# A change to a kernel

A Trainium2 kernel in raw Bass. Each change is traced through the code before it is run; then its result is given, and at the end why.

## The inputs

From the reference program:

~~~python
kernel_name = 'mk_gnn_preln_d1_gnn_r8_f166b4'
_drawn_inputs = setup_inputs
def setup_inputs(seed: int=0):
    np.random.seed(seed)
    _w = jnp.asarray
    def _rec_inputs():
        import jax
        import jax.numpy as jnp
        _gk = jax.random.key(seed)
        x = -0.000202 + 1 * jax.random.normal(jax.random.fold_in(_gk, 1), (12500, 64), jnp.float32)
        src = jax.random.randint(jax.random.fold_in(_gk, 2), (400000,), 0, 12500, jnp.int32)
        dst = jnp.minimum((12500 * jax.random.uniform(jax.random.fold_in(_gk, 3), (400000,)) ** 2.0).astype(jnp.int32), 99999)
        _o = jnp.argsort(dst, stable=True)
        src = src[_o]
        dst = dst[_o]
        edge_attr_16 = 0.000283511 + 1.00007 * jax.random.normal(jax.random.fold_in(_gk, 11), (400000, 16), jnp.float32)
        return (x, src, dst, edge_attr_16)
    x, src, dst, edge_attr_16 = _rec_inputs()
    def _L0_gnn_setup():
        import jax, jax.numpy as jnp
        import numpy as np
        N_NODES = 12500
        N_EDGES = 150000
        HIDDEN = 64
        EDGE_DIM = 16
        LN_EPS = 1e-06
        key = jax.random.key(seed)
        ks = jax.random.split(key, 10)
        node_features = jax.random.normal(ks[0], (N_NODES, HIDDEN), dtype=jnp.float32)
        edge_index = jax.random.randint(ks[1], (2, N_EDGES), 0, N_NODES, dtype=jnp.int64)
        edge_features = jax.random.normal(ks[2], (N_EDGES, EDGE_DIM), dtype=jnp.float32)
        s1 = 1.0 / np.sqrt(HIDDEN + EDGE_DIM)
        W1 = jax.random.normal(ks[3], (HIDDEN + EDGE_DIM, HIDDEN), dtype=jnp.float32) * s1
        b1 = jnp.zeros((HIDDEN,), dtype=jnp.float32)
        s2 = 1.0 / np.sqrt(HIDDEN)
        W2 = jax.random.normal(ks[4], (HIDDEN, HIDDEN), dtype=jnp.float32) * s2
        b2 = jnp.zeros((HIDDEN,), dtype=jnp.float32)
        s3 = 1.0 / np.sqrt(2 * HIDDEN)
        W3 = jax.random.normal(ks[5], (2 * HIDDEN, HIDDEN), dtype=jnp.float32) * s3
        b3 = jnp.zeros((HIDDEN,), dtype=jnp.float32)
        ln_scale = jnp.ones((HIDDEN,), dtype=jnp.float32)
        ln_bias = jnp.zeros((HIDDEN,), dtype=jnp.float32)
        return {'node_features': node_features, 'edge_features': edge_features, 'edge_index': edge_index, 'W1': W1, 'b1': b1, 'W2': W2, 'b2': b2, 'W3': W3, 'b3': b3, 'ln_scale': ln_scale, 'ln_bias': ln_bias}
    _L0_gnn_all = _L0_gnn_setup()
    _L0_gnn_in = {k: v for k, v in _L0_gnn_all.items() if k in ('W1', 'b1', 'W2', 'b2', 'W3', 'b3', 'ln_scale', 'ln_bias')}
    del _L0_gnn_all
    return {'x': x, 'src': src, 'dst': dst, 'edge_attr_16': edge_attr_16, 'L0_gnn_W1': _L0_gnn_in['W1'], 'L0_gnn_b1': _L0_gnn_in['b1'], 'L0_gnn_W2': _L0_gnn_in['W2'], 'L0_gnn_b2': _L0_gnn_in['b2'], 'L0_gnn_W3': _L0_gnn_in['W3'], 'L0_gnn_b3': _L0_gnn_in['b3'], 'L0_gnn_ln_scale': _L0_gnn_in['ln_scale'], 'L0_gnn_ln_bias': _L0_gnn_in['ln_bias']}
def setup_inputs(seed=0):
    import zlib
    import numpy as np
    out = dict(_drawn_inputs(seed))
    spreads = {'L0_gnn_b1': (0.0, 0.1),
     'L0_gnn_b2': (0.0, 0.1),
     'L0_gnn_b3': (0.0, 0.773),
     'L0_gnn_ln_scale': (1.0, 0.2),
     'L0_gnn_ln_bias': (0.0, 0.1)}
    factors = {}
    for name, (base, spread) in spreads.items():
        noise = np.random.default_rng([zlib.crc32(name.encode()), seed]).standard_normal(out[name].shape)
        drawn = base * np.exp(spread * noise) if base else spread * noise
        out[name] = jnp.asarray(drawn.astype(out[name].dtype))
    for name, factor in factors.items():
        out[name] = (out[name] * factor).astype(out[name].dtype)
    return out
~~~

## The kernel

This version passes the check below. Parts that the changes do not touch are left out, as marked.

~~~python
from contextlib import ExitStack
import concourse.bass as bass
from concourse import mybir
F32 = mybir.dt.float32
I32 = mybir.dt.int32
BF16 = mybir.dt.bfloat16
ALU = mybir.AluOpType
ACT = mybir.ActivationFunctionType
AX = mybir.AxisListType
P = 128
T = 5
SLOTS = 5
RAW = 10
W = 64
NP = 125
MAIN_P = 120
PAIRS = 5
UNIT = 10
UNITS = 2
UPDS = 3
BANK = 512
G = 8
A1 = 13
HALVES = [(0, 7), (7, 13)]
TURN = 2
LN1_EPS = 1e-5
LN2_EPS = 1e-6
def gnn_layer(nc, x, src_t, side_t, side_row, dst_t, edge_t, side_edge_t, w1, b1, w2_t, b2, w3, b3, ln_scale, ln_bias, out):
    N, H = x.shape
    MAINS, KE, _ = edge_t.shape
    SIDES = side_edge_t.shape[0]
    NCH = MAINS + SIDES
    D = KE // T
    NT = NCH * T
    MIX = SLOTS + 1
    STEPS = 2 * SLOTS
    SUPER = STEPS + 1
    DENSE = SIDES - RAW
    S = DENSE - 1
    PRE0 = MIX * RAW
    PRE = MAINS - SLOTS * RAW - STEPS * S
    SUPER0 = PRE0 + PRE
    MAIN0 = SLOTS * RAW + PRE
    FINAL = NCH - 1
    LANE = A1 * G
    PADDED = P * LANE
    PIECES = 3
    NJ = N // NP
    BJ = 2 * PAIRS
    NB = NJ // BJ
    FJ = UNIT * UNITS
    FB = NJ // FJ
    Q = max(d for d in range(1, P + 1) if NCH % d == 0)
    QS = NCH // Q
    SHIFT = W.bit_length() - 1
    assert SUPER0 + SUPER * S == FINAL and PRE >= STEPS and PRE % 2 == 0 and RAW == NB and NJ % (2 * BJ) == 0 and NJ % FJ == 0
    assert QS <= 8 and NCH <= 2 * BANK and PADDED >= N and G * H == BANK and HALVES[-1][1] == A1
    table = nc.dram_tensor("table", (PADDED, H), F32, kind="Internal").ap()
    q_dram = nc.dram_tensor("q_dram", (NP, NJ * H), F32, kind="Internal").ap()
    hT_dram = nc.dram_tensor("hT_dram", (P, NB * PAIRS * NP), F32, kind="Internal").ap()
# ... lines 61 to 63 left out
    PAD = (PADDED - N) * H // H
# ... lines 65 to 67 left out
    with ExitStack() as ctx:
        def sb(name, shape, dt=F32):
            return ctx.enter_context(nc.sbuf_tensor(name, shape, dt))
        def sem(name):
            return ctx.enter_context(nc.semaphore(name))
# ... lines 73 to 75 left out
        LANES = A1 * PIECES * G * H // 2
        lanes = region[:, 0:LANES].bitcast(BF16).rearrange("p (a c n) -> p a c n", a=A1, c=PIECES)
        at = LANES
        lane_hot = []
        for lo, hi in HALVES:
            words = (hi - lo) * P // 2
            lane_hot.append(region[:, at:at + words].bitcast(BF16).rearrange("p (a e) -> p a e", e=P))
            at += words
# ... lines 84 to 110 left out
        ident = sb("ident", [P, P])
        iota = sb("iota", [P, W])
        ones = sb("ones", [1, P])
        src_all = sb("src_all", [P, (MAINS + SLOTS) * T], I32)
# ... lines 115 to 143 left out
        mask = sb("mask", [P, T, G])
        lane_key = sb("lane_key", [P, A1])
        width = sb("width", [P, 1])
        big = sb("big", [P, RAW * T * H // 2 + NCH])
        agg_in = sums[:, 0:N].rearrange("k (p j) -> k j p", p=NP)
        raw_sq = big[:, 0:RAW * T * H // 2]
        zero_row = big[0:1, RAW * T * H // 2:RAW * T * H // 2 + NCH]
        raw_h = h_blk[:, 0, 0:T * H]
        q_blk = h_blk[0:NP, 1, :]
        y_blk = [raw[0:NP, 0:FJ * H], raw[0:NP, FJ * H:2 * FJ * H], big[0:NP, 0:FJ * H],
                 h_blk[0:NP].rearrange("p s n -> p (s n)"), region[0:NP, 0:FJ * H]]
        RAW_PAIRS = [(q, min(2 * H, (T - 2 * q) * H)) for q in range((T + 1) // 2)]
        psum = ctx.enter_context(nc.psum_tensor("psum", [P, 8 * BANK], F32))
        def bank(b, n=1):
            return psum[:, b * BANK:(b + n) * BANK]
        ps_hT = [bank(2 * s, 2).rearrange("p (i n) -> p i n", n=P) for s in range(2)]
        ps_out = [bank(4 + 2 * s, 2) for s in range(2)]
        ps_base = bank(2, 2)
        ps_lo = bank(4, 2).rearrange("p (i n) -> p i n", n=P)
        ps_hi = bank(6, 2).rearrange("p (i n) -> p i n", n=P)
        ps_edge = [bank(0), bank(5), bank(6)]
        ps_seg = bank(1)
        ps_q = bank(2, 2)
        ps_rawT = bank(3)[:, P:BANK]
        ps_wagg = bank(1)
        ps_dense = [bank(4), bank(7), bank(4), bank(7), bank(2)]
        ps_upd = [bank(2 + 2 * u, 2) for u in range(UPDS)]
        x_landed = [sem(f"x_landed{s}") for s in range(FB)]
        w_landed, dst_landed, src_landed = sem("w_landed"), sem("dst_landed"), sem("src_landed")
        first_src_landed, raw_landed = sem("first_src_landed"), sem("raw_landed")
        table_stored, r_stored, q_stored = sem("table_stored"), sem("r_stored"), sem("q_stored")
        hT_saved = [sem(f"hT_saved{s}") for s in range(2)]
        pad_zero, pad_stored = sem("pad_zero"), sem("pad_stored")
        q_back, last_q_back = sem("q_back"), sem("last_q_back")
        stage_landed, high_ready, rest_ready, middle_ready, lane_ready = (
            sem("stage_landed"), sem("high_ready"), sem("rest_ready"), sem("middle_ready"), sem("lane_ready"))
        key_landed = [sem(f"key_landed{s}") for s in range(2)]
        key_ready = [sem(f"key_ready{s}") for s in range(2)]
        low_ready, mask_ready = sem("low_ready"), sem("mask_ready")
        lane_hot_ready, burst_done, picked_ready, dense_ready, dense_z_ready = (
            sem("lane_hot_ready"), sem("burst_done"), sem("picked_ready"), sem("dense_ready"), sem("dense_z_ready"))
        edge_landed = [sem(f"edge_landed{s}") for s in range(MIX)]
        rows_landed = [sem(f"rows_landed{s}") for s in range(SLOTS)]
        ranges_landed, out_stored = sem("ranges_landed"), sem("out_stored")
        filled, consts, w_step, w_scaled = sem("filled"), sem("consts"), sem("w_step"), sem("w_scaled")
        summed, averaged, centred, squared, var_ready, std_ready, rstd_ready = (
            sem("summed"), sem("averaged"), sem("centred"), sem("squared"), sem("var_ready"), sem("std_ready"),
            sem("rstd_ready"))
        h_ready, r_ready = sem("h_ready"), sem("r_ready")
        turned, turned_copied, node_out, t_copied = (
            sem("turned"), sem("turned_copied"), sem("node_out"), sem("t_copied"))
        hT_back, q_out, q_ready = sem("hT_back"), sem("q_out"), sem("q_ready")
        wagg_ready, wagg_copied = sem("wagg_ready"), sem("wagg_copied")
        ends_ready, ends_turned, range_step, base_spread, tables_ready = (
            sem("ends_ready"), sem("ends_turned"), sem("range_step"), sem("base_spread"), sem("tables_ready"))
        idx_ready, u_ready, z_ready, msg_ready = sem("idx_ready"), sem("u_ready"), sem("z_ready"), sem("msg_ready")
        sums_zero = sem("sums_zero")
        hot_ready, rel_moved, seg_ready, sums_added, sums_whole = (
            sem("hot_ready"), sem("rel_moved"), sem("seg_ready"), sem("sums_added"), sem("sums_whole"))
        raw_summed, raw_averaged, raw_centred, raw_squared, raw_var_ready, raw_std_ready, raw_rstd_ready = (
            sem("raw_summed"), sem("raw_averaged"), sem("raw_centred"), sem("raw_squared"), sem("raw_var_ready"),
            sem("raw_std_ready"), sem("raw_rstd_ready"))
        raw_h_ready, raw_turned, raw_copied, raw_z_ready = (
            sem("raw_h_ready"), sem("raw_turned"), sem("raw_copied"), sem("raw_z_ready"))
        upd_ready, y_ready, y_squared, var2_ready, std2_ready, rstd2_ready = (
            sem("upd_ready"), sem("y_ready"), sem("y_squared"), sem("var2_ready"),
            sem("std2_ready"), sem("rstd2_ready"))
        normed, shifted, gelu_ready = sem("normed"), sem("shifted"), sem("gelu_ready")
        weights = [(w3a[0:H, :], w3[0:H, :]), (w3a[H:2 * H, :], w3[0:H, :]), (w3b[:], w3[H:2 * H, :]),
                   (w2b[:, 0:H], w2_t), (w2b[:, H:H + 1], b2.rearrange("(k a) -> k a", a=1)),
                   (w1_pair[0:H, 0:H], w1[0:H, :]), (w1_pair[H:2 * H, H:2 * H], w1[0:H, :]),
                   (w_edge[KE:KE + 1, :].rearrange("a (t h) -> a t h", t=T),
                    b1.rearrange("(a t h) -> a t h", a=1, t=1).broadcast_to([1, T, H]))]
        for t in range(T):
            weights.append((w_edge[t * D:(t + 1) * D, t * H:(t + 1) * H], w1[H:H + D, :]))
        for tile, vec in ((b3_row, b3), (scale_row, ln_scale), (bias_row, ln_bias)):
            weights.append((tile[:], vec.rearrange("(a h) -> a h", a=1).broadcast_to([NP, H])))
        W_LANDED = 16 * len(weights)
        def block_cols(b):
            return bass.ds(b * (BJ * H), BJ * H)
        def saved_cols(b):
            return bass.ds(b * (PAIRS * NP), PAIRS * NP)
        def flat_hT(s):
            return hT[:, s, :, :].rearrange("p i n -> p (i n)")
        def final_cols(i):
            return bass.ds(i * (FJ * H), FJ * H)
        def over_h(vec, n, parts_n=NP):
            return vec.rearrange("p (j a) -> p j a", a=1).broadcast_to([parts_n, n, H])
        def over_j(row, n):
            return row.rearrange("p (a h) -> p a h", a=1).broadcast_to([NP, n, H])
        def by_node(cols):
            return cols.rearrange("p (j h) -> p j h", h=H)
        squares_at = (sq[:], h_blk[0:NP].rearrange("p s n -> p (s n)"))
        def mixed_chunk(i, k):
            return i * MIX + k
        def super_chunk(s, p):
            return s * SUPER + SUPER0 + p
        def super_main(s, d):
            return s * STEPS + MAIN0 + d
        def ring(n):
            return n % SLOTS
        def step_at(p):
            return None if p == TURN else p - (p > TURN)
        def super_place(p):
            return 2 if p == SUPER - 1 else p % 2
        def wait_for(engine, semaphore, value):
            if not isinstance(value, int) or value > 0:
                engine.wait_ge(semaphore, value)
        KEY_PARTS = [(0, (T - 1) * P), ((T - 1) * P, T * P)]
        def place(k):
            return 2 if k == SLOTS - 1 else k % 2
        BUILDS = A1 // 2
        def group_cols(g, n):
            return bass.ds(g * (G * H), n * G * H)
        FIRST_SRC = RAW * T
        block = ctx.enter_context(nc.Block())
        @block.sync
        def _(sp):
            def load_edges(n, k):
                sp.dma_start(edge[0:KE, k, :], edge_t[n]).then_inc(edge_landed[k], 16)
            def load_side_edges(m):
                sp.dma_start(edge[0:KE, SLOTS, :], side_edge_t[m]).then_inc(edge_landed[SLOTS], 16)
            sp.dma_start(side_all[:, 0:FIRST_SRC], side_t[:, 0:FIRST_SRC]).then_inc(first_src_landed, 16)
            for g in range(FB):
                for lo, hi in parts:
                    sp.dma_start(xr[lo:hi, final_cols(g)], x_v[lo:hi, final_cols(g)]).then_inc(x_landed[g], 16)
            sp.wait_ge(filled, 3)
            for tile, source in weights:
# ... lines 272 to 278 left out
            with sp.Fori(0, NB // 2) as i:
                for s in range(2):
# ... lines 281 to 283 left out
                    sp.wait_ge(t_copied, b + 1)
                    for lo, hi in parts:
                        sp.dma_start(table_v[lo:hi, block_cols(b)],
                                     t_all[lo:hi, block_cols(b)]).then_inc(table_stored, 16)
            sp.wait_ge(r_ready, NB)
            for lo, hi in parts:
                sp.dma_start(out_v[lo:hi, :], xr[lo:hi, :]).then_inc(r_stored, 16)
            sp.wait_ge(range_step, 5)
            sp.dma_start(lo_row[:].rearrange("a (q s) -> a q s", q=Q), lo_q[:]).then_inc(ranges_landed, 16)
            sp.dma_start(count_row[:].rearrange("a (q s) -> a q s", q=Q), count_q[:]).then_inc(ranges_landed, 16)
            def refill(n, k, c):
                sp.wait_ge(u_ready, c + 1)
                load_edges(n + SLOTS, k)
            def refill_side(m, c):
                sp.wait_ge(u_ready, c + 1)
                load_side_edges(m + 1)
            def load_hT(b):
                sp.dma_start(flat_hT(0), hT_dram[:, saved_cols(b)]).then_inc(hT_back, 16)
            def load_stage(g, n):
                sp.dma_start(stage[:, 0:n * G * H], lanes_v[:, group_cols(g, n)]).then_inc(stage_landed, 16)
            def load_key(b, part):
                lo, hi = KEY_PARTS[part]
                sp.dma_start(key[:, lo:hi],
                             side_row[bass.ds(b, 1), lo:hi].broadcast_to([P, hi - lo])).then_inc(key_landed[part], 16)
            def next_key(b, d):
                if d in (2 * T - 3, STEPS - 1):
                    sp.wait_ge(lane_hot_ready, b * STEPS + d + 1)
                    load_key(b + 1, d == STEPS - 1)
            def load_q(i, landed):
                for lo, hi in parts:
                    sp.dma_start(y_blk[i][lo:hi, :], q_dram[lo:hi, final_cols(i)]).then_inc(landed, 16)
            def mixed_round(i, build=0, last=False):
                for k in range(SLOTS):
                    refill(i * SLOTS + k, k, mixed_chunk(i, k))
                    if k == 2:
                        sp.wait_ge(q_ready, i + 1)
                        for lo, hi in parts:
                            sp.dma_start(q_dram[lo:hi, block_cols(i)], q_blk[lo:hi, :]).then_inc(q_stored, 16)
                    if k == 3:
                        sp.wait_ge(q_stored, 32 * i + 32)
# ... lines 324 to 357 left out
            def super_round(s, last=False):
                for p in range(SUPER):
                    d = step_at(p)
                    if d is None:
                        refill_side(s + RAW, super_chunk(s, p))
                        continue
                    if not last or d < SLOTS:
                        refill(super_main(s, d), ring(MAIN0 + d), super_chunk(s, p))
                    if not last:
                        next_key(s + 1, d)
            with sp.Fori(0, S - 1) as s:
# ... lines 369 to 373 left out
        def _(pool):
# ... lines 375 to 383 left out
            nc.gpsimd.affine_select(out=ident[:], in_=ident[:], compare_op=ALU.not_equal, fill=1.0, base=0,
                                    pattern=[[-1, P]], channel_multiplier=1).then_inc(consts, 1)
            nc.gpsimd.iota(iota[:], pattern=[[1, W]], base=0, channel_multiplier=0,
                           allow_small_or_imprecise_dtypes=True).then_inc(consts, 1)
            nc.gpsimd.memset(ones[:], 1.0).then_inc(consts, 1)
            nc.gpsimd.memset(zero_row, 0.0).then_inc(consts, 1)
            nc.gpsimd.memset(first_tab[:, 0:1], 0).then_inc(consts, 1)
            nc.gpsimd.memset(msg[:, :, :, H:H + 1], 1.0).then_inc(consts, 1)
            nc.gpsimd.memset(width[:], float(W)).then_inc(consts, 1)
            nc.gpsimd.iota(lane_key[:], pattern=[[1, A1]], base=0, channel_multiplier=A1,
                           allow_small_or_imprecise_dtypes=True).then_inc(consts, 1)
            pool.wait_ge(first_src_landed, 16)
# ... lines 396 to 403 left out
            def gather(n, k):
                pool.wait_ge(idx_ready, n + 1)
                pool.nop(nofuse=True)
                for t in range(T):
                    nc.gpsimd.indirect_dma_start(
                        out=rows[:, k, t * H:(t + 1) * H], out_offset=None, in_=table[0:N, :],
                        in_offset=bass.IndirectOffsetOnAxis(ap=idx[:, k, t:t + 1], axis=0),
                    ).then_inc(rows_landed[k], 16)
# ... lines 412 to 422 left out
        def _(act):
# ... lines 424 to 431 left out
            def copy_turned(i, s, first):
                act.wait_ge(turned, 2 * i + s + 1)
                if not first:
                    act.wait_ge(node_out, 2 * i + s - 1)
                    act.wait_ge(hT_saved[s], 16 * i)
                nc.scalar.copy(hT[:, s, :, :], ps_hT[s][:, 0:PAIRS, 0:NP]).then_inc(turned_copied, 1)
            def copy_products(i, s):
                act.wait_ge(node_out, 2 * i + s + 1)
                nc.scalar.copy(t_all[:, block_cols(2 * i + s)], ps_out[s][0:NP, 0:BJ * H]).then_inc(t_copied, 1)
            def node_copies(i, first, last):
                copy_turned(i, 1, first)
                copy_products(i, 0)
                if not last:
                    copy_turned(i + 1, 0, False)
                copy_products(i, 1)
# ... lines 447 to 452 left out
            act.wait_ge(filled, 6)
            for k in range(SLOTS):
                nc.scalar.copy(idx[:, k, :], src_all[:, k * T:(k + 1) * T]).then_inc(idx_ready, 1)
            act.wait_ge(table_stored, 16 * 2 * NB)
            nc.scalar.memzero(sums_all[:, 0:PAD]).then_inc(pad_zero, 1)
            nc.scalar.memzero(sums_all[0:H + 1, PAD:N + W]).then_inc(sums_zero, 1)
            for half in range(2):
                act.wait_ge(raw_centred, 1)
                if half:
                    act.wait_ge(raw_var_ready, 1)
                nc.scalar.activation(raw_sq, raw[:, half * (RAW * T * H // 2):(half + 1) * (RAW * T * H // 2)],
                                     ACT.Square).then_inc(raw_squared, 1)
            act.wait_ge(raw_var_ready, 2)
            nc.scalar.activation(raw_std[:], raw_var[:], ACT.Sqrt, bias=eps[:, 0:1],
                                 scale=1.0 / H).then_inc(raw_std_ready, 1)
            act.wait_ge(wagg_ready, 1)
            nc.scalar.copy(w_agg[:], ps_wagg[0:H + 1, 0:H]).then_inc(wagg_copied, 1)
            act.wait_ge(consts, 9)
            def message(n, k, c, at):
                act.wait_ge(z_ready, n + 1)
                nc.scalar.activation(msg[:, at, :, 0:H], rows[:, k, :].rearrange("p (t h) -> p t h", h=H),
                                     ACT.Gelu_apprx_tanh).then_inc(msg_ready, 1)
                act.wait_ge(msg_ready, c + 1)
                nc.scalar.copy(idx[:, k, :], src_all[:, bass.ds((n + SLOTS) * T, T)]).then_inc(idx_ready, 1)
            def dense_message(b, at):
                act.wait_ge(dense_z_ready, b + 1)
                nc.scalar.activation(msg[:, at, :, 0:H], rows[:, SLOTS, :].rearrange("p (t h) -> p t h", h=H),
                                     ACT.Gelu_apprx_tanh).then_inc(msg_ready, 1)
            def turned_stage(n):
                return stage[:, 0:n * G * H].rearrange("p (a q h) -> p a h q", a=n, q=G)
            def lane_piece(i, n, piece):
                return lanes[:, bass.ds(2 * i, n), piece, :].rearrange("p a (h q) -> p a h q", q=G)
            def high_part(i, n):
                act.wait_ge(stage_landed, 16 * i + 16)
                nc.scalar.copy(lane_piece(i, n, 0), turned_stage(n)).then_inc(high_ready, 1)
            def middle_part(i, n):
                act.wait_ge(rest_ready, i + 1)
                nc.scalar.copy(lane_piece(i, n, 1), turned_stage(n)).then_inc(middle_ready, 1)
            def mixed_round(i, build=0, last=False):
                for k in range(SLOTS):
# ... lines 493 to 498 left out
                whole = sum(cols == 2 * H for _, cols in RAW_PAIRS) * P
                nc.scalar.copy(raw_hT[:, 0:T // 2, :].rearrange("p q n -> p (q n)"),
                               ps_rawT[:, 0:whole]).then_inc(raw_copied, 1)
                if T % 2:
                    nc.scalar.copy(raw_hT[0:H, T // 2, :], ps_rawT[0:H, whole:whole + P]).then_inc(raw_copied, 1)
                act.wait_ge(raw_z_ready, i + 1)
                nc.scalar.activation(msg[:, place(SLOTS), :, 0:H],
                                     ps_edge[place(SLOTS)][:, 0:T * H].rearrange("p (t h) -> p t h", h=H),
                                     ACT.Gelu_apprx_tanh).then_inc(msg_ready, 1)
            with act.Fori(0, BUILDS) as i:
# ... lines 509 to 515 left out
            def super_round(s):
                for p in range(SUPER):
                    d = step_at(p)
                    if d is None:
                        dense_message(s, super_place(p))
                    else:
                        message(super_main(s, d), ring(MAIN0 + d), super_chunk(s, p), super_place(p))
            with act.Fori(0, S) as s:
                super_round(s)
            dense_message(S, 0)
            def gelu(i):
                act.wait_ge(shifted, i + 1)
                nc.scalar.activation(y_blk[i], y_blk[i], ACT.Gelu_apprx_tanh).then_inc(gelu_ready, 1)
# ... lines 529 to 541 left out
        def _(pe):
            pe.wait_ge(consts, 2)
            pe.wait_ge(w_landed, W_LANDED)
            def turn(b, s):
                pe.wait_ge(h_ready, b + 1)
                for q in range(PAIRS):
                    last = nc.tensor.transpose(ps_hT[s][:, q, 0:NP], h_blk[0:NP, s, q * 2 * H:(q + 1) * 2 * H],
                                               ident[0:NP, 0:NP])
                last.then_inc(turned, 1)
            def products(b, s, first):
                pe.wait_ge(turned_copied, b + 1)
                if not first:
                    pe.wait_ge(t_copied, b - 1)
                for q in range(PAIRS):
                    last = nc.tensor.matmul(ps_out[s][0:NP, q * 2 * H:(q + 1) * 2 * H], hT[:, s, q, :], w1_pair[:],
                                            start=True, stop=True)
                last.then_inc(node_out, 1)
            def node_pair(i, first, last):
                turn(2 * i + 1, 1)
                products(2 * i, 0, first)
                if not last:
                    turn(2 * i + 2, 0)
                products(2 * i + 1, 1, first)
# ... lines 565 to 576 left out
            pe.wait_ge(w_step, 6)
            nc.tensor.matmul(ps_wagg[0:H + 1, 0:H], w2b[:], w3bc[:], start=True, stop=True).then_inc(wagg_ready, 1)
            pe.wait_ge(ranges_landed, 32)
            pe.wait_ge(consts, 4)
# ... lines 581 to 584 left out
            pe.wait_ge(tables_ready, 2)
            pe.wait_ge(wagg_copied, 1)
            def edge_part(r, k, at):
                pe.wait_ge(edge_landed[k], 16 * r + 16)
                nc.tensor.matmul(ps_edge[at][:, 0:T * H], edge[:, k, :], w_edge[:], start=True,
                                 stop=True).then_inc(u_ready, 1)
            def super_edge_part(s, d, at):
                edge_part(2 * s + (MAIN0 + d) // SLOTS, ring(MAIN0 + d), at)
            def dense_edge_part(b, at):
                pe.wait_ge(edge_landed[SLOTS], 16 * b + (16 * RAW + 16))
                nc.tensor.matmul(ps_edge[at][:, 0:T * H], edge[:, SLOTS, :], w_edge[:], start=True,
                                 stop=True).then_inc(u_ready, 1)
# ... lines 597 to 612 left out
            def load_first(c):
                return pe.value_load(first_tab[0:1, bass.ds(c, 1)], min_val=0, max_val=1 << 20)
            def load_end(c):
                return pe.value_load(first_tab[0:1, bass.ds(c + 1, 1)], min_val=1, max_val=1 << 20)
            def windows(at, c, first, end):
                with pe.Fori(first, end) as w:
                    pe.wait_ge(msg_ready, c + 1)
                    pe.wait_ge(hot_ready, w + 1)
                    pe.wait_ge(sums_added, w + 1)
                    for t in range(T):
                        last = nc.tensor.matmul(ps_seg[0:H + 1, 0:W], msg[:, at, t, :], hot[:, t, :],
                                                start=(t == 0), stop=(t == T - 1))
                    last.then_inc(seg_ready, 1)
            def q_part(i):
                pe.wait_ge(hT_back, 16 * i + 16)
                for q in range(PAIRS):
                    last = nc.tensor.matmul(ps_q[0:NP, q * 2 * H:(q + 1) * 2 * H], hT[:, 0, q, :], w3_pair[:],
                                            start=True, stop=True)
                last.then_inc(q_out, 1)
            def burst(b, d):
                t, half = d // 2, d % 2
                lo, hi = HALVES[half]
                pe.wait_ge(lane_hot_ready, b * STEPS + d + 1)
                if half == 0:
                    wait_for(pe, picked_ready, b * T + (-2, -1, 1, 2, 0)[t])
                for a in range(lo, hi):
                    for piece in range(PIECES):
                        last = nc.tensor.matmul(
                            ps_dense[t][:, 0:G * H], lane_hot[half][:, a - lo, :], lanes[:, a, piece, :],
                            start=(a == 0 and piece == 0), stop=(a == A1 - 1 and piece == PIECES - 1))
                last.then_inc(burst_done, 1)
# ... lines 644 to 689 left out
            def updates(g):
                if g >= UPDS:
                    pe.wait_ge(y_ready, g - UPDS + 1)
                for j in range(UNIT):
                    last = nc.tensor.matmul(ps_upd[g % UPDS][0:NP, j * H:(j + 1) * H], agg_in[:, g * UNIT + j, :],
                                            w_agg[:], start=True, stop=True)
                last.then_inc(upd_ready, 1)
# ... lines 697 to 700 left out
        def _(dve):
            def sum_x_squares(g):
                dve.wait_ge(squared, g + 1)
                nc.vector.tensor_reduce(var[:, g * FJ:(g + 1) * FJ], by_node(squares_at[g % 2]), AX.X,
                                        ALU.add).then_inc(var_ready, 1)
            for g in range(FB):
# ... lines 707 to 712 left out
                nc.vector.tensor_tensor(by_node(hq[0:NP, final_cols(g)]), by_node(xr[:, final_cols(g)]),
                                        over_h(mean[:, js], FJ), ALU.subtract).then_inc(centred, 1)
                if g >= 2:
                    sum_x_squares(g - 2)
# ... lines 717 to 721 left out
            def node_block(i, first):
                for s in range(2):
                    b = 2 * i + s
                    if not first:
                        dve.wait_ge(turned, b - 1)
                        dve.wait_ge(r_ready, b - 1)
# ... lines 728 to 751 left out
            dve.wait_ge(w_scaled, 3)
            nc.vector.tensor_scalar(w3bc[:], w3b[:], wsum[0:H, 1:2], None, ALU.subtract).then_inc(w_step, 1)
            nc.vector.tensor_scalar(b3_c[:], b3_row[:], wsum[0:NP, 2:3], None, ALU.subtract).then_inc(w_step, 1)
            for lo in (0, H):
                last = nc.vector.tensor_scalar(w3_pair[lo:lo + H, lo:lo + H], w3a[lo:lo + H, :],
                                               wsum[lo:lo + H, 0:1], None, ALU.subtract)
            last.then_inc(w_step, 1)
            dve.wait_ge(ends_turned, 1)
            nc.vector.tensor_reduce(lo_q[:], ps_lo[0:Q, 0:QS, :], AX.X, ALU.min).then_inc(range_step, 1)
            nc.vector.tensor_reduce(hi_q[:], ps_hi[0:Q, 0:QS, :], AX.X, ALU.max).then_inc(range_step, 1)
            dve.wait_ge(range_step, 2)
            nc.vector.tensor_tensor(span_q[:], hi_q[:], lo_q[:], ALU.subtract).then_inc(range_step, 1)
            dve.wait_ge(range_step, 3)
            nc.vector.tensor_scalar(shift_q[:], span_q[:], SHIFT, None, ALU.arith_shift_right).then_inc(range_step, 1)
# ... lines 766 to 772 left out
            nc.vector.tensor_tensor(by_node(raw[:]), by_node(raw[:]), over_h(raw_mean[:], RAW * T, P),
                                    ALU.subtract).then_inc(raw_centred, 1)
            def sum_raw_squares(half):
                dve.wait_ge(raw_squared, half + 1)
                nc.vector.tensor_reduce(raw_var[:, half * (RAW * T // 2):(half + 1) * (RAW * T // 2)], by_node(raw_sq),
                                        AX.X, ALU.add).then_inc(raw_var_ready, 1)
            dve.wait_ge(ranges_landed, 32)
            dve.wait_ge(consts, 6)
            nc.vector.tensor_copy(base_tab[:], lo_row[:])
            nc.vector.tensor_tensor_scan(first_tab[:, 1:NCH + 1], count_row[:], zero_row, 0.0,
                                         ALU.add, ALU.add).then_inc(tables_ready, 1)
            sum_raw_squares(0)
            dve.wait_ge(base_spread, 1)
            nc.vector.tensor_tensor(
                rel.rearrange("p (c t) -> p c t", t=T), by_chunk,
                ps_base[:, 0:NCH].rearrange("p (c a) -> p c a", a=1).broadcast_to([P, NCH, T]),
                ALU.subtract).then_inc(tables_ready, 1)
            sum_raw_squares(1)
            dve.wait_ge(raw_std_ready, 1)
            nc.vector.reciprocal(raw_rstd[:], raw_std[:]).then_inc(raw_rstd_ready, 1)
            dve.wait_ge(raw_rstd_ready, 1)
            dve.wait_ge(tables_ready, 2)
            dve.wait_ge(sums_zero, 1)
            dve.wait_ge(consts, 9)
            dve.wait_ge(src_landed, 32)
            dve.wait_ge(pad_stored, 16)
            iota_t = iota[:].rearrange("p (a w) -> p a w", a=1).broadcast_to([P, T, W])
            def argument(r, k, c, at):
                dve.wait_ge(rows_landed[k], 16 * T * r + 16 * T)
                dve.wait_ge(u_ready, c + 1)
                nc.vector.tensor_tensor(rows[:, k, :], rows[:, k, :], ps_edge[at][:, 0:T * H],
                                        ALU.add).then_inc(z_ready, 1)
            def super_argument(s, d, c, at):
                argument(2 * s + (MAIN0 + d) // SLOTS, ring(MAIN0 + d), c, at)
            def one_hot(rel_c):
                nc.vector.tensor_tensor(
                    hot[:], rel_c.rearrange("p (t a) -> p t a", a=1).broadcast_to([P, T, W]), iota_t,
                    ALU.is_equal).then_inc(hot_ready, 1)
            def move(rel_c, w):
                dve.wait_ge(hot_ready, w + 1)
                nc.vector.tensor_tensor(rel_c, rel_c, width[:].broadcast_to([P, T]), ALU.subtract).then_inc(rel_moved, 1)
            def add_window(base, n, w):
                start = nc.s_assert_within(
                    base + n * W, 0, N - 1,
                    skip_runtime_bounds_check_because="the last window starts at or below the highest dst")
                window = sums[:, bass.ds(start, W)]
                dve.wait_ge(seg_ready, w + 1)
                nc.vector.tensor_tensor(window, window, ps_seg[0:H + 1, 0:W], ALU.add).then_inc(sums_added, 1)
            def load_base(c):
                return dve.value_load(base_tab[0:1, bass.ds(c, 1)], min_val=0, max_val=N - 1)
            def load_end(c):
                return dve.value_load(first_tab[0:1, bass.ds(c + 1, 1)], min_val=1, max_val=1 << 20)
            def load_first(c):
                return dve.value_load(first_tab[0:1, bass.ds(c, 1)], min_val=0, max_val=1 << 20)
            def more_windows(rel_c, first, base, end):
                with dve.If(end > first + 1):
                    with dve.Fori(first + 1, end) as w:
                        dve.wait_ge(rel_moved, w)
                        one_hot(rel_c)
                        move(rel_c, w)
                        add_window(base, w - first, w)
            def raw_norm(i):
                nc.vector.scalar_tensor_tensor(
                    out=by_node(raw_h), in0=by_node(raw[:, bass.ds(i * (T * H), T * H)]), scalar=0.0,
                    in1=over_h(raw_rstd[:, bass.ds(i * T, T)], T, P), op0=ALU.max,
                    op1=ALU.mult).then_inc(raw_h_ready, 1)
            def add_q(i):
                dve.wait_ge(q_out, i + 1)
                nc.vector.tensor_tensor(by_node(q_blk), by_node(ps_q[0:NP, 0:BJ * H]),
                                        over_j(b3_c[:], BJ), ALU.add).then_inc(q_ready, 1)
            def turned_stage(n):
                return stage[:, 0:n * G * H].rearrange("p (a q h) -> p a h q", a=n, q=G)
            def lane_piece(i, n, piece):
                return lanes[:, bass.ds(2 * i, n), piece, :].rearrange("p a (h q) -> p a h q", q=G)
            def rest_part(i, n):
                dve.wait_ge(high_ready, i + 1)
                nc.vector.tensor_tensor(turned_stage(n), turned_stage(n), lane_piece(i, n, 0),
                                        ALU.subtract).then_inc(rest_ready, 1)
            def low_part(i, n):
                dve.wait_ge(middle_ready, i + 1)
                nc.vector.tensor_tensor(lane_piece(i, n, 2), turned_stage(n), lane_piece(i, n, 1),
                                        ALU.subtract).then_inc(lane_ready, 1)
            def shift_key(b, part):
                lo, hi = KEY_PARTS[part]
                dve.wait_ge(key_landed[part], b * 16 + 16)
                nc.vector.tensor_scalar(key[:, lo:hi], key[:, lo:hi], G.bit_length() - 1, None,
                                        ALU.arith_shift_right).then_inc(key_ready[part], 1)
            def lane_one_hot(b, d):
                t, half = d // 2, d % 2
                lo, hi = HALVES[half]
                dve.wait_ge(key_ready[t == T - 1], b + 1)
                wait_for(dve, burst_done, b * STEPS + d - 1)
                nc.vector.tensor_tensor(
                    lane_hot[half],
                    key[:, t * P:(t + 1) * P].rearrange("p (a e) -> p a e", a=1).broadcast_to([P, hi - lo, P]),
                    lane_key[:, lo:hi].rearrange("p (a e) -> p a e", e=1).broadcast_to([P, hi - lo, P]),
                    ALU.is_equal).then_inc(lane_hot_ready, 1)
            def make_mask(b):
                nc.vector.tensor_scalar(low[:], side_all[:, bass.ds(b * T + RAW * T, T)], G - 1, None,
                                        ALU.bitwise_and).then_inc(low_ready, 1)
                dve.wait_ge(low_ready, b + 1)
                nc.vector.tensor_tensor(
                    mask[:], low[:].rearrange("p (t a) -> p t a", a=1).broadcast_to([P, T, G]),
                    iota[:, 0:G].rearrange("p (t a) -> p t a", t=1).broadcast_to([P, T, G]),
                    ALU.is_equal).then_inc(mask_ready, 1)
            def pick(b, t):
                dve.wait_ge(burst_done, b * STEPS + 2 * t + 2)
                dve.wait_ge(mask_ready, b + 1)
                wait_for(dve, dense_ready, b * T + t)
                picked_v = picked.rearrange("p (h a) -> p h a", a=G)
                nc.vector.tensor_tensor(
                    picked_v, ps_dense[t][:, 0:G * H].rearrange("p (h a) -> p h a", a=G),
                    mask[:, t, :].rearrange("p (h a) -> p h a", h=1).broadcast_to([P, H, G]),
                    ALU.mult).then_inc(picked_ready, 1)
                dve.wait_ge(picked_ready, b * T + t + 1)
                nc.vector.tensor_reduce(rows[:, SLOTS, t * H:(t + 1) * H], picked_v, AX.X,
                                        ALU.add).then_inc(dense_ready, 1)
            def dense_argument(b, c, at):
                dve.wait_ge(dense_ready, b * T + T)
                dve.wait_ge(u_ready, c + 1)
                nc.vector.tensor_tensor(rows[:, SLOTS, :], rows[:, SLOTS, :], ps_edge[at][:, 0:T * H],
                                        ALU.add).then_inc(dense_z_ready, 1)
            def mixed_round(i, build=0):
                c = mixed_chunk(i, 0)
                end, next_base = load_first(c), load_base(c)
                for k in range(MIX):
                    c = mixed_chunk(i, k)
                    first, base, end = end, next_base, load_end(c)
                    rel_c = rel[:, bass.ds(c * T, T)]
                    one_hot(rel_c)
                    if k < SLOTS - 1:
                        argument(i, k + 1, c + 1, place(k + 1))
                    elif k == SLOTS:
                        argument(i + 1, 0, c + 1, 0)
                    if k < MIX - 1:
                        next_base = load_base(c + 1)
                    move(rel_c, first)
                    add_window(base, 0, first)
                    more_windows(rel_c, first, base, end)
                    if build and k == 1:
                        rest_part(i, build)
# ... lines 914 to 930 left out
            for j in range(PRE):
                c, n, d = PRE0 + j, SLOTS * RAW + j, j - (PRE - STEPS)
                first, base, end = end, next_base, load_end(c)
                rel_c = rel[:, c * T:(c + 1) * T]
                one_hot(rel_c)
                if 0 <= d < STEPS - 1:
                    lane_one_hot(0, d + 1)
                if d == STEPS - 1:
                    shift_key(1, 0)
                    lane_one_hot(1, 0)
                if d >= 2 and d % 2 == 0:
                    pick(0, d // 2 - 1)
                argument((n + 1) // SLOTS, ring(n + 1), c + 1, (j + 1) % 2)
                next_base = load_base(c + 1)
                move(rel_c, first)
                add_window(base, 0, first)
                more_windows(rel_c, first, base, end)
            def super_round(s, last=False):
                c = super_chunk(s, 0)
                end, next_base = load_first(c), load_base(c)
                for p in range(SUPER):
                    c, d = super_chunk(s, p), step_at(p)
                    first, base, end = end, next_base, load_end(c)
                    rel_c = rel[:, bass.ds(c * T, T)]
                    one_hot(rel_c)
                    if p + 1 == TURN:
                        dense_argument(s, c + 1, super_place(TURN))
                    elif p + 1 < SUPER:
                        super_argument(s, step_at(p + 1), c + 1, super_place(p + 1))
                    elif not last:
                        super_argument(s + 1, 0, c + 1, 0)
                    if d is None:
                        make_mask(s + 1)
                    elif d < STEPS - 1:
                        lane_one_hot(s + 1, d + 1)
                    elif not last:
                        shift_key(s + 2, 0)
                        lane_one_hot(s + 2, 0)
                    if d == 0:
                        pick(s, T - 1)
                    elif d is not None and d % 2 == 0:
                        pick(s + 1, d // 2 - 1)
                    if d == 3:
                        shift_key(s + 1, 1)
                    if p + 1 < SUPER:
                        next_base = load_base(c + 1)
                    move(rel_c, first)
                    if last and p + 1 == SUPER:
                        pick(s + 1, T - 1)
                        dense_argument(s + 1, FINAL, 0)
                    add_window(base, 0, first)
                    more_windows(rel_c, first, base, end)
            with dve.Fori(0, S - 1) as s:
                super_round(s)
            super_round(S - 1, last=True)
            first, base, end = load_first(FINAL), load_base(FINAL), load_end(FINAL)
            rel_c = rel[:, FINAL * T:(FINAL + 1) * T]
            one_hot(rel_c)
            move(rel_c, first)
            add_window(base, 0, first)
            more_windows(rel_c, first, base, end)
            windows = dve.value_load(first_tab[0:1, NCH:NCH + 1], min_val=NCH, max_val=1 << 20)
            dve.wait_ge(sums_added, windows + 1)
            dve.sem_inc(sums_whole, 1)
            def add_updates(i):
                if i == 0:
                    dve.wait_ge(q_back, 32 * (FB - 1))
                if i == FB - 1:
                    dve.wait_ge(last_q_back, 32)
                for u in range(UNITS):
                    g = i * UNITS + u
                    y = y_blk[i][:, u * UNIT * H:(u + 1) * UNIT * H]
                    dve.wait_ge(upd_ready, g + 1)
                    nc.vector.tensor_tensor(y, y, ps_upd[g % UPDS][0:NP, 0:UNIT * H], ALU.add).then_inc(y_ready, 1)
            def normalise(i):
                y, js = by_node(y_blk[i]), slice(i * FJ, (i + 1) * FJ)
                dve.wait_ge(std2_ready, i + 1)
                nc.vector.reciprocal(rstd[:, js], std[:, js]).then_inc(rstd2_ready, 1)
                dve.wait_ge(rstd2_ready, i + 1)
                nc.vector.tensor_tensor(y, y, over_h(rstd[:, js], FJ), ALU.mult).then_inc(normed, 1)
                dve.wait_ge(normed, 2 * i + 1)
                nc.vector.tensor_tensor(y, y, over_j(scale_row[:], FJ), ALU.mult).then_inc(normed, 1)
                dve.wait_ge(normed, 2 * i + 2)
                nc.vector.tensor_tensor(y, y, over_j(bias_row[:], FJ), ALU.add).then_inc(shifted, 1)
# ... lines 1015 to 1022 left out
_INS = ["x", "src_t", "side_t", "side_row", "dst_t", "edge_t", "side_edge_t", "w1", "b1", "w2_t", "b2", "w3", "b3", "ln_scale", "ln_bias"]
def kernel(x, src, dst, edge_attr_16, L0_gnn_W1, L0_gnn_b1, L0_gnn_W2, L0_gnn_b2, L0_gnn_W3, L0_gnn_b3,
# ... lines 1025 to 1029 left out
    E, D = edge_attr.shape
# ... lines 1031 to 1033 left out
    side = [(r + 1) * (SLOTS + 1) - 1 for r in range(RAW)]
    side += [RAW * (SLOTS + 1) + pre + b * (2 * SLOTS + 1) + TURN for b in range(dense - 1)] + [chunks - 1]
    main = [c for c in range(chunks) if c not in set(side)]
    src_c = src.reshape(chunks, T * P)
    edge_c = edge_attr.reshape(chunks, T, P, D).transpose(0, 1, 3, 2).reshape(chunks, T * D, P)
# ... lines 1039 to 1048 left out
    for name in _INS:
        a = np.ascontiguousarray(laid[name])
        arrays[f"in_{name}"] = a
        args.append(nc.dram_tensor(f"in_{name}", a.shape, mybir.dt.from_np(a.dtype), kind="ExternalInput").ap())
    out = nc.dram_tensor("out", x.shape, F32, kind="ExternalOutput").ap()
# ... lines 1054 to 1057 left out
~~~

## The check

Each version is built for the chip and then run in the instruction-level simulator with its race detector on. The run must end, and the outputs must be finite and agree with the reference within bounds. A version can fail by a data race, a semaphore race, a deadlock, NaN or inf, wrong values, a read of memory that it has not written, or a refusal by the build. The simulator fills memory that was never written with NaN and refuses most reads of bytes that still belong to an earlier tile.

## Change 1, to the kernel above

~~~diff
--- before.py
+++ after.py
@@ -161,13 +161,14 @@
         ps_base = bank(2, 2)
         ps_lo = bank(4, 2).rearrange("p (i n) -> p i n", n=P)
         ps_hi = bank(6, 2).rearrange("p (i n) -> p i n", n=P)
-        ps_edge = [bank(0), bank(5), bank(6)]
-        ps_seg = bank(1)
-        ps_q = bank(2, 2)
-        ps_rawT = bank(3)[:, P:BANK]
+        ps_edge = [bank(0), bank(1), bank(2)]
+        ps_seg = bank(3)
+        ps_iota, ps_lane_key, ps_width = bank(4)[:, 0:W], bank(4)[:, W:W + A1], bank(4)[:, W + A1:W + A1 + 1]
+        ps_q = bank(5, 2)
+        ps_rawT = bank(7)
         ps_wagg = bank(1)
-        ps_dense = [bank(4), bank(7), bank(4), bank(7), bank(2)]
-        ps_upd = [bank(2 + 2 * u, 2) for u in range(UPDS)]
+        ps_dense = [bank(5), bank(6), bank(5), bank(6), bank(7)]
+        ps_upd = [bank(b, 2) for b in (0, 2, 5)]
         x_landed = [sem(f"x_landed{s}") for s in range(FB)]
         w_landed, dst_landed, src_landed = sem("w_landed"), sem("dst_landed"), sem("src_landed")
         first_src_landed, raw_landed = sem("first_src_landed"), sem("raw_landed")
@@ -193,7 +194,7 @@
         turned, turned_copied, node_out, t_copied = (
             sem("turned"), sem("turned_copied"), sem("node_out"), sem("t_copied"))
         hT_back, q_out, q_ready = sem("hT_back"), sem("q_out"), sem("q_ready")
-        wagg_ready, wagg_copied = sem("wagg_ready"), sem("wagg_copied")
+        wagg_ready, wagg_copied, tables_copied = sem("wagg_ready"), sem("wagg_copied"), sem("tables_copied")
         ends_ready, ends_turned, range_step, base_spread, tables_ready = (
             sem("ends_ready"), sem("ends_turned"), sem("range_step"), sem("base_spread"), sem("tables_ready"))
         idx_ready, u_ready, z_ready, msg_ready = sem("idx_ready"), sem("u_ready"), sem("z_ready"), sem("msg_ready")
@@ -468,6 +469,10 @@
             act.wait_ge(wagg_ready, 1)
             nc.scalar.copy(w_agg[:], ps_wagg[0:H + 1, 0:H]).then_inc(wagg_copied, 1)
             act.wait_ge(consts, 9)
+            act.wait_ge(range_step, 2)
+            nc.scalar.copy(ps_iota, iota[:]).then_inc(tables_copied, 1)
+            nc.scalar.copy(ps_lane_key, lane_key[:]).then_inc(tables_copied, 1)
+            nc.scalar.copy(ps_width, width[:]).then_inc(tables_copied, 1)
             def message(n, k, c, at):
                 act.wait_ge(z_ready, n + 1)
                 nc.scalar.activation(msg[:, at, :, 0:H], rows[:, k, :].rearrange("p (t h) -> p t h", h=H),
@@ -794,9 +799,10 @@
             dve.wait_ge(tables_ready, 2)
             dve.wait_ge(sums_zero, 1)
             dve.wait_ge(consts, 9)
+            dve.wait_ge(tables_copied, 3)
             dve.wait_ge(src_landed, 32)
             dve.wait_ge(pad_stored, 16)
-            iota_t = iota[:].rearrange("p (a w) -> p a w", a=1).broadcast_to([P, T, W])
+            iota_t = ps_iota.rearrange("p (a w) -> p a w", a=1).broadcast_to([P, T, W])
             def argument(r, k, c, at):
                 dve.wait_ge(rows_landed[k], 16 * T * r + 16 * T)
                 dve.wait_ge(u_ready, c + 1)
@@ -810,7 +816,7 @@
                     ALU.is_equal).then_inc(hot_ready, 1)
             def move(rel_c, w):
                 dve.wait_ge(hot_ready, w + 1)
-                nc.vector.tensor_tensor(rel_c, rel_c, width[:].broadcast_to([P, T]), ALU.subtract).then_inc(rel_moved, 1)
+                nc.vector.tensor_tensor(rel_c, rel_c, ps_width.broadcast_to([P, T]), ALU.subtract).then_inc(rel_moved, 1)
             def add_window(base, n, w):
                 start = nc.s_assert_within(
                     base + n * W, 0, N - 1,
@@ -865,7 +871,7 @@
                 nc.vector.tensor_tensor(
                     lane_hot[half],
                     key[:, t * P:(t + 1) * P].rearrange("p (a e) -> p a e", a=1).broadcast_to([P, hi - lo, P]),
-                    lane_key[:, lo:hi].rearrange("p (a e) -> p a e", e=1).broadcast_to([P, hi - lo, P]),
+                    ps_lane_key[:, lo:hi].rearrange("p (a e) -> p a e", e=1).broadcast_to([P, hi - lo, P]),
                     ALU.is_equal).then_inc(lane_hot_ready, 1)
             def make_mask(b):
                 nc.vector.tensor_scalar(low[:], side_all[:, bass.ds(b * T + RAW * T, T)], G - 1, None,
@@ -873,7 +879,7 @@
                 dve.wait_ge(low_ready, b + 1)
                 nc.vector.tensor_tensor(
                     mask[:], low[:].rearrange("p (t a) -> p t a", a=1).broadcast_to([P, T, G]),
-                    iota[:, 0:G].rearrange("p (t a) -> p t a", t=1).broadcast_to([P, T, G]),
+                    ps_iota[:, 0:G].rearrange("p (t a) -> p t a", t=1).broadcast_to([P, T, G]),
                     ALU.is_equal).then_inc(mask_ready, 1)
             def pick(b, t):
                 dve.wait_ge(burst_done, b * STEPS + 2 * t + 2)
@@ -953,12 +959,6 @@
                     first, base, end = end, next_base, load_end(c)
                     rel_c = rel[:, bass.ds(c * T, T)]
                     one_hot(rel_c)
-                    if p + 1 == TURN:
-                        dense_argument(s, c + 1, super_place(TURN))
-                    elif p + 1 < SUPER:
-                        super_argument(s, step_at(p + 1), c + 1, super_place(p + 1))
-                    elif not last:
-                        super_argument(s + 1, 0, c + 1, 0)
                     if d is None:
                         make_mask(s + 1)
                     elif d < STEPS - 1:
@@ -972,6 +972,12 @@
                         pick(s + 1, d // 2 - 1)
                     if d == 3:
                         shift_key(s + 1, 1)
+                    if p + 1 == TURN:
+                        dense_argument(s, c + 1, super_place(TURN))
+                    elif p + 1 < SUPER:
+                        super_argument(s, step_at(p + 1), c + 1, super_place(p + 1))
+                    elif not last:
+                        super_argument(s + 1, 0, c + 1, 0)
                     if p + 1 < SUPER:
                         next_base = load_base(c + 1)
                     move(rel_c, first)
~~~

### Trace

1. Hunks in order.
   - PSUM map: `ps_edge` goes from banks 0,5,6 to 0,1,2. `ps_seg` goes from 1 to 3. `ps_q` goes from 2-3 to 5-6. `ps_rawT` goes from bank 3 past column 128 to all of bank 7. `ps_dense` goes from 4,7,4,7,2 to 5,6,5,6,7. `ps_upd` goes from 2-3,4-5,6-7 to 0-1,2-3,5-6. `ps_iota`, `ps_lane_key` and `ps_width` are new, in bank 4.
   - Semaphore: `tables_copied` is added.
   - ACT: a wait on `range_step` 2, then three copies into bank 4.
   - DVE: a wait on `tables_copied` 3; `iota_t` now points at PSUM.
   - `move`, `lane_one_hot` and `make_mask` each take their constant from PSUM.
   - `super_round` on DVE: the argument block moves from just after `one_hot` to after the lane, mask, pick and `shift_key` work.

2. Sizes. Bank 4 uses columns 0-63, 64-76 and 77, or 78 of 512. `ps_q` holds BJ*H = 640 columns in pieces of 128 at 0,128,256,384,512; the last starts bank 6, so no matmul crosses a bank. `ps_rawT` needs 2*128 + 128 = 384 columns and bank 7 has 512. `ps_upd` uses 640 columns in pieces of 64, and 512 is a multiple of 64. `ps_edge` uses 320 and `ps_dense` uses 512. All fit.

3. Operand legality. Does a DVE instruction now have two PSUM tensor inputs? The Trainium skill's PSUM page says the second would be read as zeros. `one_hot`: in0 is `rel`, in1 is PSUM. `rel` is not among the PSUM views; it is a tensor written by the `ps_base` subtraction and sliced over all chunks. `move`: `rel_c` and `ps_width`. `lane_one_hot`: `key`, a DMA destination and so SBUF, with `ps_lane_key`. `make_mask`: `low` with `ps_iota`. `pick` has `ps_dense` and `mask`, and `mask` stays in SBUF. Every one has a single PSUM input. ACT's writes are fp32 into an F32 psum tensor, which is the allowed width.

4. First writes to bank 4. Earlier users are `ps_out[0]` (banks 4-5) and `ps_lo` (4-5). `ps_out[0]` is read by ACT's own `copy_products`, before `ps_lo` reuses the bank. `ps_lo` is read by the reduce that makes `range_step` 1; the second reduce makes 2, and that semaphore's earlier counts can only come from these two. ACT's `act.wait_ge(range_step, 2)` therefore covers the read of bank 4, and the reads follow `ends_turned`, so the PE writes are done too. The sources `iota`, `lane_key` and `width` come from gpsimd; `act.wait_ge(consts, 9)` stands just ahead, the same count DVE uses.

5. Reads of bank 4. All users of the three views are defined after `dve.wait_ge(tables_copied, 3)`. Three copies give exactly three increments. Later bank 4 writers: edge 0,1,2; seg 3; q 5,6; dense 5,6,7; rawT 7; upd 0,1,2,3,5,6. None is 4. Bank 4 is touched by DVE alone from then on, so no PE or ACT collision is possible there.

6. Can the new waits form a cycle? ACT needs `range_step` 2, made by DVE before its table and raw-normalisation work. ACT also needs `wagg_ready`, which PE gives after `w_step` 6, before PE waits on ranges. DVE reaches `tables_copied` after `raw_rstd`; ACT's `raw_std` precedes the copies. DVE's `sum_raw_squares` needs ACT squares, also earlier on ACT. No cycle.

7. Reused banks at the start of the chunk work. `ps_edge[1]` is bank 1, the old `ps_wagg`: ACT reads that, and PE has `pe.wait_ge(wagg_copied, 1)` before `edge_part`. `ps_edge[2]` and `ps_seg` are banks 2 and 3, where `ps_base` lies: DVE's read raises `tables_ready` to 2, and PE has `pe.wait_ge(tables_ready, 2)`. `ps_q` on 5-6 replaces `ps_lo`/`ps_hi`/`ps_out`; `ranges_landed` 32 is downstream of `range_step` 5 and covers the reductions. `ps_out[1]` in 6-7 was read before ACT's last `t_copied`; `ps_hi` had already reused those banks. Closed.

8. Mixed rounds. q uses 5 and 6, rawT 7, edge 0-2, seg 3. `place(5)` = 1 gives the raw sum bank 1, `place(4)` = 2 gives bank 2, and both differ from the seg bank. The old overlap of q and rawT on bank 3 is gone. The body of the PE round is left out, but its waits now guard fewer shared banks.

9. Dense on 5 and 6 after q. Does the first burst hit a `ps_q` still being read? `burst(0,0)` waits `lane_hot_ready` 1. The b=0 lane work belongs to the run of PRE chunks (d=0 makes index 1; index 0 is in lines left out). The PRE windows also need `sums_added` from DVE instructions behind the last `add_q`. The VectorE queue is strict FIFO. The index 0 call itself is hidden, so this rests on its being after the last q addition. Bank 7: PE's raw product needs `raw_copied`, so ACT has finished with it.

10. Dense reuse inside a block. Thresholds are (-2,-1,1,2,0). t=0 shares bank 5 with t=2 of the previous block: needs (b-1)*5+3 = 5b-2. t=1 with t=3: 5b-1. t=2 after t=0: 5b+1. t=3 after t=1: 5b+2. t=4 owns bank 7: 5b. The pattern 5,6,5,6,7 has the same sharing as 4,7,4,7,2, so the thresholds hold. An accumulation group of t in one bank is not interrupted by t+1 in the other.

11. The reorder: data. p=0: d=0, `pick(s,4)` fills the last part of rows; p=1: `dense_argument(s)` waits `dense_ready` 5s+5, already issued. p=2: `make_mask(s+1)`, after `pick(s,4)` read the old mask. p=3: d=2, `pick(s+1,0)` overwrites `rows[:, SLOTS]`; the p=2 `add_window` waited `seg_ready`, which follows the dense message. p=10, not last: `super_argument(s+1,0)` touches main rows, not key or mask. In the last round p=10 has no main argument, and the final dense argument stays behind `pick(s+1,4)`.

12. The reorder: a cycle? A pick at d waits for bursts up to (s+1, d-1); does PE need the argument of p+1 before those? `windows` of p+1 needs `one_hot` of p+1, which was already behind the pick. An `edge_part` has only an `edge_landed` wait. SP's refill needs `u_ready`, not `z_ready`. The PRE loop already has lane work, pick, then argument. At p=0 `pick(s,4)` waits for 10(s+1) bursts, whose lane one-hots all precede it. At d=3 `shift_key(s+1,1)` needs a load that SP issues after `lane_hot_ready` 10(s+1), already made. At d=9 `shift_key(s+2,0)` needs `lane_hot_ready` 10(s+1)+8, made at d=6. PE's `super_round` is left out, yet no printed wait closes a cycle.

13. The reorder: edge banks. Places are p%2, and 2 at p=10. A later edge part on the same bank must follow the argument; `windows` of that chunk waits `msg_ready` c+1, which follows `z_ready`. That chain does not depend on where the argument sits in the DVE step.

14. Tail. Updates write 0-1, 2-3 and 5-6. Last readers are edge banks 1 and 2 in the last round's main arguments, edge bank 0 in the final dense argument, seg bank 3 in the final `add_window`, and picks on 5-7. All come before `dve.sem_inc(sums_whole, 1)`, behind a wait on all `sums_added`. PE's wait is in a left-out part; the old map reused seg-era banks under it too. `g - UPDS + 1` still matches three buffers.

15. Weighing. No fault was found. The riskiest new access is the first dense burst on banks 5 and 6 after `ps_q`, held by `pe.wait_ge(lane_hot_ready, b * STEPS + d + 1)` and the DVE queue; next is ACT's write to bank 4, closed by `act.wait_ge(range_step, 2)`. A pass is expected; the remaining risk is an order in the hidden PE rounds.

Verdict before the run: it passes the check (chance of passing: 87 in 100).

### Result

The version passed the check. It also gave the right result on a Trainium2 chip.

## Why change 1 passed

A near version failed with a data race:

~~~text
PsumBankConflict: PSUM bank conflict (core 0): DVE READ(psum) and the earlier PE WRITE(psum) both use PSUM bank 1, partitions 0-31, and nothing orders them: the earlier instruction is PE instruction #120 and engine DVE is only synchronized with PE instructions through #115.
Prior Instruction I-1755 :  PE Matmult out=[dt.float32@psum_set+512:[[4096, 65], [1, 64]]] in=[dt.float32@hot_set+256:[[320, 128], [1, 64]], dt.float32@msg_set+260:[[975, 128], [1, 65]]] start_tensor_calc=False stop_tensor_calc=True tile_size=(128, 128) tile_position=(0, 0)  update:S[seg_ready]++1
[cut]
~~~

From that version to this one:

~~~diff
--- before.py
+++ after.py
@@ -162,12 +162,12 @@
         ps_lo = bank(4, 2).rearrange("p (i n) -> p i n", n=P)
         ps_hi = bank(6, 2).rearrange("p (i n) -> p i n", n=P)
-        ps_edge = [bank(0), bank(5), bank(6)]
-        ps_seg = bank(1)
-        ps_q = bank(2, 2)
-        ps_rawT = bank(3)[:, P:BANK]
+        ps_edge = [bank(0), bank(1), bank(2)]
+        ps_seg = bank(3)
+        ps_iota, ps_lane_key, ps_width = bank(4)[:, 0:W], bank(4)[:, W:W + A1], bank(4)[:, W + A1:W + A1 + 1]
+        ps_q = bank(5, 2)
+        ps_rawT = bank(7)
         ps_wagg = bank(1)
-        ps_iota, ps_lane_key, ps_width = bank(1)[:, W:2 * W], bank(1)[:, 2 * W:2 * W + A1], bank(1)[:, 2 * W + A1:2 * W + A1 + 1]
-        ps_dense = [bank(4), bank(7), bank(4), bank(7), bank(2)]
-        ps_upd = [bank(2 + 2 * u, 2) for u in range(UPDS)]
+        ps_dense = [bank(5), bank(6), bank(5), bank(6), bank(7)]
+        ps_upd = [bank(b, 2) for b in (0, 2, 5)]
         x_landed = [sem(f"x_landed{s}") for s in range(FB)]
         w_landed, dst_landed, src_landed = sem("w_landed"), sem("dst_landed"), sem("src_landed")
@@ -470,4 +470,5 @@
             nc.scalar.copy(w_agg[:], ps_wagg[0:H + 1, 0:H]).then_inc(wagg_copied, 1)
             act.wait_ge(consts, 9)
+            act.wait_ge(range_step, 2)
             nc.scalar.copy(ps_iota, iota[:]).then_inc(tables_copied, 1)
             nc.scalar.copy(ps_lane_key, lane_key[:]).then_inc(tables_copied, 1)
~~~

The easiest place to break was the bank that holds the new constants. DVE now reads `ps_iota`, `ps_width` and `ps_lane_key` all through the chunk loops, while PE keeps writing window sums. The line that keeps it right is `ps_iota, ps_lane_key, ps_width = bank(4)[:, 0:W], ...`: no printed later view (`ps_edge` 0-2, `ps_seg` 3, `ps_q` 5-6, `ps_rawT` 7, `ps_dense` 5-7, `ps_upd` 0-3 and 5-6) includes bank 4. Its earlier `ps_lo` readers are covered by `act.wait_ge(range_step, 2)`, since `range_step` 1 is the reduce of `ps_lo`.

The near version put the three views in bank 1, columns from W on, beside `ps_seg = bank(1)`. Its message names a PE matmul that updates `seg_ready` and a DVE PSUM read in bank 1, partitions 0-31. The columns are disjoint, but the PSUM page's rule is by bank and quadrant, not by address. DVE waits for `seg_ready` only in `add_window`, so `move`, `lane_one_hot` or `make_mask`, which stand between a window's `one_hot` and its `add_window`, can read while the matmul runs. `one_hot` itself cannot: it follows the previous window's `add_window`, and PE waits on `hot_ready` before the next window's matmuls. The printed part of the message does not name the DVE instruction; in the printed chunk code, the only DVE reads of bank 1 besides `add_window`, which waits, are these constant reads. The same page has such an overlap raise `PSUM_COLLISION` on the chip; for the near version that is not run.

The trace in hindsight. The forecast was right. Step 5 decided it, by listing every later user's banks and finding none on 4; step 4 closed the first write. Step 3 rightly counted one PSUM input per instruction.

Step 12's count for `shift_key(s+2,0)` holds when recounted: `next_key` waits `b * STEPS + d + 1` with b=s+1, d=7, which is 10(s+1)+8, and `lane_one_hot(s+1, 7)`, made at d=6, supplies it.

Steps 8, 9, 12 and 14 rested partly on left-out lines, mostly of PE; in step 9 the hidden index 0 call is a DVE one. The pass settles for the simulator the doubts over the first burst after `ps_q` and over the updates' wait; the chip run gave the right result.

To carry over. When constants move into PSUM and are read throughout a loop, list every bank that another engine accesses during that loop: disjoint columns of one bank do not separate them, and the first write needs a wait that covers another engine's earlier reads of the bank.
